# A change to a kernel

A Trainium2 kernel in raw Bass. Each change is traced through the code before it is run; then its result is given, and at the end why.

## The inputs

From the reference program:

~~~python
kernel_name = 'mk_recurrent_d1_jaxref_r8_78caa7'
~~~

The reference program's inputs, by name, type and shape:

~~~text
L0_attn_hidden_states: float32 [2, 1024, 512]
L0_attn_in_proj_w: float32 [10304, 512]
L0_attn_conv_weight: float32 [6144, 4]
L0_attn_conv_bias: float32 [6144]
L0_attn_dt_bias: float32 [64]
L0_attn_A_log: float32 [64]
L0_attn_D: float32 [64]
L0_attn_norm_weight: float32 [4096]
L0_attn_out_proj_w: float32 [512, 4096]
L0_ffn_lora_A: float32 [8, 16, 512]
L0_ffn_lora_B: float32 [8, 512, 16]
L0_ffn_W: float32 [512, 512]
L0_ffn_bias: float32 [512]
L0_ffn_lora_weights: float32 [8]
~~~

## The kernel

This version passes the check below. Parts that the changes do not touch are left out, as marked.

~~~python
from contextlib import ExitStack
import concourse.bass as bass
from concourse import mybir
F32 = mybir.dt.float32
F32R = mybir.dt.float32r
ALU = mybir.AluOpType
ACT = mybir.ActivationFunctionType
P = 128
SQ = 32
BATCH, SEQ, DM = 2, 1024, 512
HEADS, HD, NS, GROUPS, TAPS = 64, 64, 128, 8, 4
INNER = HEADS * HD
GC = INNER // GROUPS
GH = HEADS // GROUPS
CONV = INNER + 2 * GROUPS * NS
KT = DM // P
XT = GC // P
MT = XT + 2
TT = XT + 1
QUADS = P // SQ
BLK = 512
NCH = SEQ // P
CPB = BLK // P
# ... lines 24 to 30 left out
N = NB * CPB
TOK = BATCH * NCH
# ... lines 33 to 37 left out
TAIL = N - CPB
AHEAD = (N - 1, N - 3, N - 2)
# ... lines 40 to 42 left out
    def wait_ge(self, sem, n):
        if n > self.passed.get(sem.name, 0):
            self.passed[sem.name] = n
            self.engine.wait_ge(sem, n)
def batch(i):
    return i // (NCH * GROUPS)
def group(i):
    return i // NCH
def inner(i):
    return (NCH - 1) * (i // NCH) + min(i % NCH, NCH - 2) + 1
# ... lines 53 to 58 left out
def decayed(i):
    return (NCH - 2) * (i // NCH) + min(i % NCH, NCH - 3) + 1
# ... lines 61 to 64 left out
def conv_early(i):
    nb, r = i // CPB + 1, i % CPB
    return nb * MT + 2 * r - 1 if r and nb < NB else None
def conv_late(i):
    nb, r = i // CPB + 1, i % CPB
    return nb * MT + 2 * r if r < CPB - 1 and nb < NB else None
def taps_done(k):
    return (TAPS - 1) * (k + 1)
def tile_of(k):
    nb, at = divmod(k, MT)
# ... lines 75 to 88 left out
def heads_bc(ap, n=HD):
    return ap.unsqueeze(2).to_broadcast([P, GH, n])
def by_head(ap):
    return ap.rearrange("p (h c) -> p h c", h=GH)
def build(nc, hidden, w_in_t, conv_w, conv_b, dt_bias, a_log, d_skip, norm_w, w_out_t,
          lora_a, lora_b_t, w_ffn_t, ffn_bias, lora_w, out):
    ctx = ExitStack()
    with ctx:
# ... lines 97 to 118 left out
        wout_hi = sb("wout_hi", [P, XT, DM], F32R)
# ... lines 120 to 125 left out
        xw = sb("xw", [P, GC])
        squares = sb("squares", [P, QUADS, TT, SQ])
        x_tok = [sb(f"x_tok{i}", [P, QUADS, XT, SQ]) for i in range(2)]
        b_tok = [sb(f"b_tok{i}", [P, NS]) for i in range(2)]
        square = sb("square", [P, GC])
        square_sum = sb("square_sum", [P, P])
# ... lines 132 to 135 left out
        state = [sb(f"state{i}", [NS, GC]) for i in range(2)]
        prefix_dt = sb("prefix_dt", [P, NCH, P])
        total_bc = sb("total_bc", [P, NCH * HEADS])
# ... lines 139 to 152 left out
        mean_square = sb("mean_square", [P, 2])
        rstd_col = sb("rstd_col", [P, 2])
        half = sb("half", [P, 1])
        eps = sb("eps", [P, 1])
# ... lines 157 to 160 left out
        turned_x, ps_g = bank("turned_x"), bank("ps_g")
        ps_gate, ps_out, ps_y, ps_s = bank("ps_gate"), bank("ps_out"), bank("ps_y"), bank("ps_s")
        turned = [turned_x, ps_g]
        S = {name: sem(name) for name in """
            lora_par par eye loraw lora_b stat mv var half rstd norm turn_x hi lo
            wffn landed_ffn landed_dt mm_ffn ffn_wl ffn_wh ffn_lo biased ffn_copy ffn_act landed_bias ffn_st0 ffn_st1 ffn_st2 ffn_st3
            nega mm_dt z absz e u negc lnu ru cru dt da dexp zero estart dstart pfx mm_pt pt
            st_decays10 st_decays11 st_decays00 st_decays01 st_totals10 st_totals11 st_totals00 st_totals01
            st_prefix0 st_prefix1 landed_totals0 landed_totals1
# ... lines 170 to 178 left out
        landed_tok = [S["landed_tok0"], S["landed_tok1"]]
        landed_x = [sem(f"landed_x{c}") for c in range(NCH)]
        landed_prefix = [sem(f"landed_prefix{c}") for c in range(NCH)]
# ... lines 182 to 188 left out
        landed_totals = [S["landed_totals0"], S["landed_totals1"]]
# ... lines 190 to 202 left out
        def staged(at, cols):
            return stage[at][:, 0:KT * cols].rearrange("p (t c) -> p t c", t=KT)
# ... lines 205 to 215 left out
        def decay_room(i):
            if i in AHEAD:
                at = AHEAD.index(i)
                return stage[1][:, GH * P:] if at == 0 else stage[0][:, (at - 1) * GH * P:at * GH * P]
            return decay[i % 3][:, :]
        def last_room(i):
            return last[AHEAD.index(i)] if i in AHEAD else last[0]
        def decays_landed(i):
            return (landed_ahead[AHEAD.index(i)], 16) if i in AHEAD else (landed_decay[i % 3], 16 * (i // 3 + 1))
        def lasts(i):
            return (S["last_ahead"], AHEAD.index(i)) if i in AHEAD else (S["last"], inner(i))
# ... lines 227 to 242 left out
        def x_of(tokens):
            return tokens[:, :, :, :].rearrange("p a t i -> p t a i")
# ... lines 245 to 262 left out
        def _(e):
# ... lines 264 to 275 left out
            def rate_totals(q):
                b, j = RATES[q]
                first = j * CPB
# ... lines 279 to 298 left out
            def fetch_conv_x(g):
                at = 0 if g == 0 else 1
# ... lines 301 to 304 left out
            def fetch_conv_bc(g):
# ... lines 306 to 308 left out
                for i in range(2):
                    e.dma_start(staged(1, 2 * NS)[:, :, i * NS:(i + 1) * NS],
                                in_cols(2 * INNER + (i * GROUPS + g % GROUPS) * NS, NS)).then_inc(landed_stage[1], 16)
            def fetch_gate(g):
# ... lines 313 to 315 left out
                else:
                    w.wait_ge(S["hi_out"], XT * g)
                    w.wait_ge(S["lo_out"], XT * g)
                e.dma_start(staged(0, GC), in_cols(g % GROUPS * GC, GC)).then_inc(landed_stage[0], 16)
# ... lines 320 to 324 left out
            def fetch_decays(i):
                b, c = batch(i), i % NCH
                if i == AHEAD[0]:
                    w.wait_ge(S["hi_cx"], KT * BATCH * GROUPS)
                    w.wait_ge(S["lo_cx"], KT * BATCH * GROUPS)
                    w.wait_ge(S["hi_cbc"], KT * BATCH * GROUPS)
                    w.wait_ge(S["lo_cbc"], KT * BATCH * GROUPS)
                elif i in AHEAD:
                    w.wait_ge(S["hi_out"], XT * BATCH * GROUPS)
                    w.wait_ge(S["lo_out"], XT * BATCH * GROUPS)
                else:
                    w.wait_ge(S["mm_in"], i - 2)
# ... lines 337 to 344 left out
            def fetch_rows(i):
                b, c, k, g = batch(i), i % NCH, later(i) - 1, group(i) % GROUPS
                w.wait_ge(S["mm_in"], i - 1)
# ... lines 348 to 351 left out
            def store_turned(i):
                w.wait_ge(S["turned"], i + 1)
                w.wait_ge(landed_tok[i % 2], 32 * (i // 2))
# ... lines 355 to 358 left out
            def fetch_tokens(i):
                w.wait_ge(S["st_turned"], 16 * QUADS * (i + 1))
                if i >= 2:
                    w.wait_ge(S["dtx"], i - 1)
                    w.wait_ge(S["xw"], inner(i - 2))
                    w.wait_ge(S["mm_u"], inner(i - 2))
                e.dma_start(x_tok[i % 2][:, :, :, :].rearrange("p a t i -> p a (t i)"),
                            turned_d[i % 2, :, :, 0:P]).then_inc(landed_tok[i % 2], 16)
                e.dma_start(b_tok[i % 2][:, :].rearrange("p (a i) -> p a i", i=SQ),
                            turned_d[i % 2, :, :, P:P + SQ]).then_inc(landed_tok[i % 2], 16)
# ... lines 369 to 380 left out
            def reload_prefix(i):
                c = i - TURN
                w.wait_ge(S["dtx"], i)
                w.wait_ge(S["last"], inner(i - 1))
                w.wait_ge(S["sdec"], decayed(i - 2))
                w.wait_ge(st_prefix[c // CPB], 16)
                e.dma_start(prefix_dt[:, c, :], prefix_d[:, c, :]).then_inc(landed_prefix[c], 16)
                w.wait_ge(st_totals[1, c // CPB], 16)
                e.dma_start(total_bc[:, c * HEADS:(c + 1) * HEADS],
                            totals_d[1, c].partition_broadcast(P)).then_inc(landed_prefix[c], 16)
            def fetch_last(f):
# ... lines 392 to 396 left out
                elif apart(f):
                    w.wait_ge(S["hi_cx"], KT * BATCH * GROUPS)
                    w.wait_ge(S["lo_cx"], KT * BATCH * GROUPS)
                    w.wait_ge(S["hi_cbc"], KT * BATCH * GROUPS)
                    w.wait_ge(S["lo_cbc"], KT * BATCH * GROUPS)
# ... lines 402 to 404 left out
                for st in ffn_st:
                    w.wait_ge(st, 16 * TOK // CPB)
# ... lines 407 to 409 left out
            def store(f):
                b, c = f // NCH, f % NCH
                w.wait_ge(S["fin2"], f + 1)
                w.wait_ge(S["osum"], N if f == TOK - 1 else 0)
# ... lines 414 to 421 left out
            for i in range(2):
                e.dma_start(dt_raw[:, :, i * HEADS:(i + 1) * HEADS],
                            in_cols(INNER + CONV, HEADS)).then_inc(S["landed_dt"], 16)
# ... lines 425 to 429 left out
            for s in range(STEPS):
# ... lines 431 to 433 left out
                if t is not None:
                    b, c = token(t)
                    w.wait_ge(S["biased"], t + 1)
# ... lines 437 to 449 left out
                if s == 23:
                    store_turned(0)
                    fetch_tokens(0)
            for i in range(N + DRAIN):
                f = finished(i)
                g, at = divmod(i, NCH)
                left = BATCH * GROUPS - 1 - g
                if i + 1 <= TAIL:
                    fetch_decays(i + 1)
                if i == TAIL - 6:
                    fetch_decays(AHEAD[0])
                if i == TAIL - 2:
                    fetch_decays(AHEAD[1])
                    fetch_decays(AHEAD[2])
                if 0 <= i - TURN < NCH:
                    reload_prefix(i)
                    blk, r = divmod(i - TURN, CPB)
                    for c in ((0, 1), (2,), (3,), ())[r]:
                        fetch_normed(blk * CPB + c)
                if i + 1 < N and (i + 1) % NCH:
# ... lines 470 to 475 stand in the diff
                    store(finished(i - 1))
                if f is not None and f <= NCH:
                    fetch_last(f)
# ... lines 479 to 492 stand in the diff
                w.wait_ge(st_decays[b, j], 16)
                w.wait_ge(st_totals[b, j], 16)
                w.wait_ge(st_rows[b, j], 16)
            for st in ffn_st:
                w.wait_ge(st, 16 * TOK // CPB)
            w.wait_ge(S["st_turned"], 16 * QUADS * N)
            for j in range(NBLK):
                w.wait_ge(st_prefix[j], 16)
        @block.scalar
        def _(e):
            w = Waits(e)
            def split_hi(hi, raw, tiles, done):
                for t in tiles:
                    e.activation(hi[:, t, :], raw[:, t, :], ACT.Copy).then_inc(done, 1)
            def split_gate(g, tiles):
                w.wait_ge(landed_stage[0], 32 + 32 * g)
                for t in tiles:
                    w.wait_ge(S["mm_gate"], NCH * g - CPB + t + 1 if g > 0 else 0)
                    e.activation(wgate_hi[:, :, chunk_cols(t)], staged(0, GC)[:, :, chunk_cols(t)],
                                 ACT.Copy).then_inc(S["hi_gate"], 1)
            def split_conv_x(g, tiles):
# ... lines 514 to 518 left out
                split_hi(wconv_hi[:, :, 0:GC], staged(0 if g == 0 else 1, GC), tiles, S["hi_cx"])
            def split_conv_bc(g, tiles):
# ... lines 521 to 523 left out
                split_hi(wconv_hi[:, :, GC:], staged(1, 2 * NS), tiles, S["hi_cbc"])
            def conv(k):
                nb, m, blk, tile = tile_of(k)
                ps, acc = ps_conv[k % 2], xc[nb % 2][:, m, :]
                tap = convw_sb[:, tile, TAPS - 1:TAPS]
                w.wait_ge(S["mm_conv"], k + 1)
                if blk == 0:
                    w.wait_ge(S["edge_sum"], (TAPS - 1) * (nb // NBLK))
                    e.activation(tails[:, m, :], ps[:, BLK - TAPS + 1:], ACT.Copy).then_inc(S["tail"], 1)
                w.wait_ge(S["par"], 128)
                if nb == 0:
                    w.wait_ge(S["ffn_wh"], KT)
                    w.wait_ge(S["ffn_lo"], KT)
                elif nb == 1:
                    w.wait_ge(S["biased"], TOK)
                else:
                    w.wait_ge(S["mm_in"], CPB * (nb - 1))
                    w.wait_ge(S["skip"], CPB * (nb - 1))
                first = 0
                if blk:
                    first = TAPS - 1
                    w.wait_ge(S["edge_sum"], (TAPS - 1) * (nb // NBLK + 1))
                    for c in range(first):
                        e.activation(acc[:, c:c + 1], ps[:, c:c + 1], ACT.Identity, bias=edge[:, m, c:c + 1], scale=tap)
                e.activation(acc[:, first:], ps[:, first:], ACT.Identity, bias=convb_sb[:, tile, 0:1],
                             scale=tap).then_inc(S["tap0"], 1)
            def silu(k):
                nb, m, blk, tile = tile_of(k)
                w.wait_ge(S["taps"], taps_done(k))
                e.activation(xc[nb % 2][:, m, :], xc[nb % 2][:, m, :], ACT.Silu).then_inc(S["silu"], 1)
            def rate(q, part):
                b, j = RATES[q]
                zs, es, us, ds = rate_rooms(q)
                if part == 0:
# ... lines 558 to 561 left out
                    if q == 3:
                        w.wait_ge(S["turn_x"], TOK)
                    w.wait_ge(S["z"], q)
                    e.activation(zs, ps_out[:, :], ACT.Identity,
                                 bias=dtb_sb[:, 0:1]).then_inc(S["z"], 1)
# ... lines 567 to 569 left out
                elif part == 2:
# ... lines 571 to 577 left out
                    e.activation(us, ds, ACT.Exp, scale=-1.0).then_inc(S["ru"], 1)
# ... lines 579 to 581 left out
                elif part == 5:
# ... lines 583 to 586 left out
                    e.activation(prefix_dt[:, j * CPB:(j + 1) * CPB, :],
                                 ps_s[:, :].rearrange("p (c i) -> p c i", i=P), ACT.Copy).then_inc(S["pt"], 1)
# ... lines 589 to 597 left out
            for dst, src in [(dtb_sb[0:HEADS, :], dt_bias), (dtb_sb[HEADS:P, :], dt_bias),
                             (nega_sb[0:HEADS, :], a_log), (nega_sb[HEADS:P, :], a_log),
# ... lines 600 to 602 left out
            def gate_silu(k):
                w.wait_ge(S["mm_gate"], k + 1)
                w.wait_ge(S["yg"], k - CPB + 1 if k >= CPB else 0)
                if k < CPB:
                    w.wait_ge(ffn_st[k], 16 * TOK // CPB)
                e.activation(gate_slot(k), turns(gate_bank(k)), ACT.Silu).then_inc(S["sgate"], 1)
            for s in range(STEPS):
# ... lines 610 to 613 left out
                if 1 <= s <= TOK and s != NORM_AHEAD:
                    norm_hi(s - 1)
                if s == 3:
                    norm_hi(s)
                    for t in range(KT):
                        w.wait_ge(S["ffn_wl"], t + 1)
                        e.activation(wout_hi[:, t, :], ffn_raw[:, t, :], ACT.Copy).then_inc(S["ffn_wh"], 1)
# ... lines 621 to 623 left out
                if CONV_AT < s <= CONV_AT + MT:
                    conv(s - 1 - CONV_AT)
                t = linear_at(s - 1)
                if t is not None:
                    w.wait_ge(S["mm_ffn"], KT + t + 1)
                    w.wait_ge(S["biased"], t - 1)
# ... lines 630 to 639 left out
                for k in {0: (0, 1, 2), 1: (3,), 2: (4, 5)}.get(s - GATE_AT, ()):
                    silu(k)
# ... lines 642 to 650 left out
            def seed(i):
                w.wait_ge(S["skip"], i + 1)
                w.wait_ge(S["lo2"], i if i <= TAIL else i - 1)
                w.wait_ge(S["sgate"], CPB if i < TAIL else N)
                e.activation(y_bank(i)[:, :], skip[:, :], ACT.Copy).then_inc(S["seed"], 1)
            steps = prefix_dt[:, :, :].rearrange("p c i -> p (c i)")
            for i in range(N + DRAIN):
                m, u = i - 1, i - DRAIN
                g, at = divmod(i, NCH)
# ... lines 660 to 678 stand in the diff
                        w.wait_ge(S["pt"], 3 + at // CPB)
                    else:
                        w.wait_ge(landed_prefix[at], 32)
                    w.wait_ge(S["mm_in"], i - 1)
                    first = at * P + HEADS + g % GROUPS * GH
                    for h in range(GH):
# ... lines 685 to 690 stand in the diff
                    if m == 0:
                        w.wait_ge(S["mm_pt"], 2)
# ... lines 693 to 712 stand in the diff
                        w.wait_ge(S["par"], 128)
                        for t in range(XT):
                            tile = g % GROUPS * XT + t
                            e.activation(staged(0, DM)[:, t, :], staged(0, DM)[:, t, :], ACT.Copy,
# ... lines 717 to 723 stand in the diff
                f = finished(i)
                if f is not None:
                    factor, _, landed = last_rooms(f)
                    w.wait_ge(landed, 32 * landings(f))
                    e.activation(factor, factor, ACT.Silu).then_inc(S["ffn_act"], 1)
        @block.vector
        def _(e):
            w = Waits(e)
            def stats_of(t):
# ... lines 733 to 739 left out
                e.tensor_scalar(rstd[:, c:c + 1], mean_var[:, c, 1:2], EPS, None, ALU.add).then_inc(S["var"], 1)
            def norm_apply(t):
# ... lines 742 to 744 left out
                e.tensor_scalar(buf, buf, mean_var[:, c, 0:1], rstd[:, c:c + 1], ALU.subtract,
                                ALU.mult).then_inc(S["norm"], 1)
# ... lines 747 to 756 left out
            def taps(k):
                nb, m, blk, tile = tile_of(k)
                ps, acc = ps_conv[k % 2], xc[nb % 2][:, m, :]
                w.wait_ge(S["tap0"], k + 1)
                for d in range(1, TAPS):
                    w.wait_ge(S["taps"], taps_done(k - 1) + d - 1 if d > 1 else 0)
                    e.scalar_tensor_tensor(acc[:, d:], ps[:, 0:BLK - d], convw_sb[:, tile, TAPS - 1 - d:TAPS - d],
                                           acc[:, d:], ALU.mult, ALU.add).then_inc(S["taps"], 1)
            def turn(i):
                nb = i // CPB
                w.wait_ge(S["silu"], max(conv_no(nb, t) for t in range(TT)) + 1)
                w.wait_ge(S["st_turned"], 16 * QUADS * i)
                e.transpose(squares[:, :, :, :].rearrange("p b t i -> p t b i"),
                            xc[nb % 2][:, 0:TT, block_cols(i % NCH)].rearrange("p t (b j) -> p t b j", j=SQ)
                            ).then_inc(S["turned"], 1)
            def rate(q, part):
                b, j = RATES[q]
                zs, es, us, ds = rate_rooms(q)
                heads = slice(0, HEADS)
                def starts(buf):
                    return buf.rearrange("p (c i) -> p c i", i=P)[heads, :, 0:1]
                if part == 1:
# ... lines 779 to 781 left out
                    e.scalar_tensor_tensor(es, zs, -1.0, zs, ALU.mult, ALU.min).then_inc(S["absz"], 1)
                elif part == 2:
                    w.wait_ge(S["e"], q + 1)
                    e.tensor_scalar(us, es, 1.0, None, ALU.add).then_inc(S["u"], 1)
                    w.wait_ge(S["u"], q + 1)
                    e.scalar_tensor_tensor(es, us, -1.0, es, ALU.add, ALU.subtract).then_inc(S["negc"], 1)
                elif part == 3:
                    w.wait_ge(S["ru"], q + 1)
                    e.tensor_tensor(es, es, us, ALU.mult).then_inc(S["cru"], 1)
# ... lines 791 to 794 left out
                    e.scalar_tensor_tensor(ds, zs, 0.0, ds, ALU.max, ALU.add).then_inc(S["dt"], 1)
                    w.wait_ge(S["dt"], 2 * q + 2)
                    w.wait_ge(S["nega"], 3)
                    e.tensor_scalar(us, ds, nega_sb[:, 0:1], EXP_ZERO, ALU.mult, ALU.max).then_inc(S["da"], 1)
                elif part == 4:
# ... lines 800 to 807 left out
                    e.tensor_tensor_scan(ds[heads, :], es[heads, :], zs[heads, :], 0.0, ALU.mult,
                                         ALU.add).then_inc(S["pfx"], 1)
            for s in range(STEPS):
# ... lines 811 to 822 left out
                if s == 1:
                    w.wait_ge(S["lora_par"], 16)
                    e.tensor_scalar(loraw_sb[:, :], loraw_sb[:, :], LORA_SCALE, None, ALU.mult).then_inc(S["loraw"], 1)
                    w.wait_ge(S["wffn"], 32)
                    w.wait_ge(S["loraw"], 1)
                    e.tensor_scalar(lora_bs_sb, lora_b_sb, loraw_sb[:, 0:1], None, ALU.mult).then_inc(S["lora_b"], 1)
                if s == 3:
                    w.wait_ge(S["landed_ffn"], 16)
                    for t in range(KT):
                        w.wait_ge(S["mm_ffn"], t + 1)
                        e.tensor_tensor(ffn_raw[:, t, :], ffn_raw[:, t, :], lora_bank(t)[:, :],
                                        ALU.add).then_inc(S["ffn_wl"], 1)
# ... lines 835 to 840 left out
                if s == 6:
                    w.wait_ge(S["nega"], 2)
                    e.tensor_scalar(nega_sb[:, :], nega_sb[:, :], -1.0, None, ALU.mult).then_inc(S["nega"], 1)
# ... lines 844 to 846 left out
                if CONV_AT < s <= CONV_AT + MT:
                    taps(s - 1 - CONV_AT)
# ... lines 849 to 853 left out
            def fin(f, sums):
                acc = out_sum[:, f % NCH, :]
                factor, addend, _ = last_rooms(f)
                w.wait_ge(S["osum"], sums)
                w.wait_ge(S["ffn_act"], f + 1)
                e.tensor_tensor(acc, acc, factor, ALU.mult).then_inc(S["fin1"], 1)
                w.wait_ge(S["fin1"], f + 1)
                w.wait_ge(S["fin2"], f)
                e.tensor_tensor(acc, acc, addend, ALU.add).then_inc(S["fin2"], 1)
            def fin_in_place(u, f):
                acc = out_sum[:, f % NCH, :]
                w.wait_ge(S["osum"], u - NCH + 1)
                e.scalar_tensor_tensor(ps_out[:, :], ps_out[:, :], rstd_col[:, u % 2:u % 2 + 1], acc, ALU.mult,
                                       ALU.add).then_inc(S["osum"], 1)
            def fin_rest(u, f):
                acc = out_sum[:, f % NCH, :]
                factor, addend, _ = last_rooms(f)
                w.wait_ge(S["osum"], u + 1)
                w.wait_ge(S["ffn_act"], f + 1)
                e.tensor_tensor(ps_out[:, :], ps_out[:, :], factor, ALU.mult).then_inc(S["fin1"], 1)
                w.wait_ge(S["fin1"], f + 1)
                w.wait_ge(S["fin2"], f)
                e.tensor_tensor(acc, ps_out[:, :], addend, ALU.add).then_inc(S["fin2"], 1)
            def step_sizes(i):
                g = group(i) % GROUPS
                return prefix_dt[:, i % NCH, HEADS + g * GH:HEADS + (g + 1) * GH]
            def scan(i):
                d = decay_room(i)
                w.wait_ge(*decays_landed(i))
# ... lines 883 to 888 stand in the diff
                    if i in AHEAD:
                        w.wait_ge(landed_prefix[i % NCH], 32)
                    e.tensor_tensor(last_room(i)[:, :, :], by_head(d)[:, :, P - 1:P].to_broadcast([P, GH, 2]),
                                    step_sizes(i).unsqueeze(2).to_broadcast([P, GH, 2]),
                                    ALU.mult).then_inc(lasts(i)[0], 1)
            def mixing_matrix(i):
                u, d = i - DRAIN, decay_room(i)
                w.wait_ge(*scanned(i))
                w.wait_ge(S["mm_g"], i + 1)
                w.wait_ge(S["var2"], u + 1 if u >= 0 else 0)
                if i < N - 1:
                    w.wait_ge(*lasts(i))
                else:
# ... lines 902 to 920 stand in the diff
                        w.wait_ge(S["pt"], 3 + c // CPB)
                        w.wait_ge(landed_totals[c // CPB], 16)
                    else:
# ... lines 924 to 929 stand in the diff
                    new = state[(group(m) + cm) % 2]
                    w.wait_ge(S["mm_u"], inner(m))
                    w.wait_ge(S["sdec"], decayed(m - 1) if m > 0 else 0)
                    if cm > 0:
                        e.tensor_tensor(new[:, :], ps_s[:, :], new[:, :], ALU.add).then_inc(S["state"], 1)
                    else:
                        w.wait_ge(S["mm_in"], m - 1)
                        e.tensor_copy(new[:, :], ps_s[:, :]).then_inc(S["state"], 1)
                if 0 <= m < N:
# ... lines 939 to 946 stand in the diff
                    acc, scale = out_sum[:, u % NCH, :], rstd_col[:, u % 2:u % 2 + 1]
                    if u < N - 1:
                        w.wait_ge(S["mm_out"], u + 1)
                        w.wait_ge(S["rstd2"], u + 1)
                    if group(u) % GROUPS == 0:
                        if batch(u) > 0:
                            w.wait_ge(S["stored"], 16 * (u % NCH + 1))
                        e.tensor_scalar(acc, ps_out[:, :], scale, None, ALU.mult).then_inc(S["osum"], 1)
                    elif u == N - 1:
                        factor = last_rooms(TOK - 1)[0]
                        fin(TOK - 1, u - NCH + 1)
                        w.wait_ge(S["mm_out"], u + 1)
                        w.wait_ge(S["rstd2"], u + 1)
                        e.scalar_tensor_tensor(factor, ps_out[:, :], scale, factor, ALU.mult,
                                               ALU.mult).then_inc(S["last_out"], 1)
                        w.wait_ge(S["last_out"], 1)
                        w.wait_ge(S["fin2"], TOK)
                        e.tensor_tensor(acc, acc, factor, ALU.add).then_inc(S["osum"], 1)
                    elif finished(i) is not None and in_place(finished(i)):
                        fin_in_place(u, finished(i))
                    else:
                        w.wait_ge(S["osum"], u - NCH + 1)
# ... lines 969 to 974 stand in the diff
                    e.tensor_tensor(ynt_lo[:, :, :], turns(y_bank(m)), ynt_hi[:, :, :].bitcast(F32),
                                    ALU.subtract).then_inc(S["lo2"], 1)
                f = finished(i)
                if f is not None and in_place(f):
                    fin_rest(u, f)
                if u == N - 2:
                    fin(f, u + 1)
                if i < N and conv_early(i) is not None:
                    taps(conv_early(i))
                if i <= TAIL:
# ... lines 985 to 990 stand in the diff
            def split_lo(lo, raw, hi, tiles, done):
                for t in tiles:
                    e.tensor_tensor(lo[:, t, :], raw[:, t, :], hi[:, t, :].bitcast(F32), ALU.subtract).then_inc(done, 1)
            def split_gate(g, tiles):
                for t in tiles:
                    cols = chunk_cols(t)
                    w.wait_ge(S["hi_gate"], XT * g + t + 1)
                    e.tensor_tensor(wgate_lo[:, :, cols], staged(0, GC)[:, :, cols], wgate_hi[:, :, cols].bitcast(F32),
                                    ALU.subtract).then_inc(S["lo_gate"], 1)
            def split_conv_x(g, tiles):
                for t in tiles:
                    w.wait_ge(S["hi_cx"], KT * g + t + 1)
                    split_lo(wconv_lo[:, :, 0:GC], staged(0 if g == 0 else 1, GC), wconv_hi[:, :, 0:GC], [t], S["lo_cx"])
            def split_conv_bc(g, tiles):
                for t in tiles:
                    w.wait_ge(S["hi_cbc"], KT * g + t + 1)
                    split_lo(wconv_lo[:, :, GC:], staged(1, 2 * NS), wconv_hi[:, :, GC:], [t], S["lo_cbc"])
            def split_out(g, tiles):
                for t in tiles:
                    w.wait_ge(S["hi_out"], XT * g + t + 1)
                    split_lo(wout_lo, staged(0, DM), wout_hi, [t], S["lo_out"])
            def edges(g):
                tiles = slice(g % GROUPS * MT, (g % GROUPS + 1) * MT)
                w.wait_ge(S["tail"], MT * (g + 1))
                w.wait_ge(S["tap0"], MT * (2 * g + 1))
                w.wait_ge(S["par"], 128)
                for d in range(TAPS - 1, 0, -1):
                    w.wait_ge(S["edge_sum"], (TAPS - 1) * g + TAPS - 1 - d)
                    e.tensor_tensor(edge_in[:, :, 0:d], tails[:, :, TAPS - 1 - d:],
                                    convw_sb[:, tiles, TAPS - 1 - d:TAPS - d].to_broadcast([P, MT, d]),
                                    ALU.mult).then_inc(S["edge_in"], 1)
                    w.wait_ge(S["edge_in"], (TAPS - 1) * g + TAPS - d)
                    before = convb_sb[:, tiles, :].to_broadcast([P, MT, d]) if d == TAPS - 1 else edge[:, :, 0:d]
                    e.tensor_tensor(edge[:, :, 0:d], edge_in[:, :, 0:d], before,
                                    ALU.add).then_inc(S["edge_sum"], 1)
            def norm_rstd(t):
                c = token(t)[1]
                w.wait_ge(S["var"], t + 1)
                w.wait_ge(S["half"], 1)
                e.tensor_tensor(rstd[:, c:c + 1], rstd[:, c:c + 1], half[:, :], ALU.pow).then_inc(S["rstd"], 1)
            def fin_multiply(f):
# ... lines 1032 to 1034 left out
                w.wait_ge(S["osum"], (b * GROUPS + GROUPS - 1) * NCH + c + 1)
                w.wait_ge(S["ffn_act"], f + 1)
                e.tensor_tensor(acc, acc, factor, ALU.mult).then_inc(S["fin1"], 1)
            def fin_add(f):
# ... lines 1039 to 1041 left out
                e.tensor_tensor(acc, acc, last_rooms(f)[1], ALU.add).then_inc(S["fin2"], 1)
            e.memset(eye8[:, :, :], 0.0).then_inc(S["eye"], 1)
            w.wait_ge(S["eye"], 1)
            e.affine_select(out=eye8[:, :, :], in_=eye8[:, :, :], compare_op=ALU.not_equal, fill=1.0, base=0,
                            pattern=[[0, GH], [-1, P]], channel_multiplier=1).then_inc(S["eye"], 1)
            e.memset(ones[:, :], 1.0).then_inc(S["eye"], 1)
            e.memset(half[:, :], -0.5).then_inc(S["half"], 1)
            e.memset(eps[:, :], EPS).then_inc(S["half"], 1)
            for s in range(STEPS):
                if s == NORM_AHEAD:
                    for t in range(KT):
                        w.wait_ge(S["ffn_wl"], t + 1)
                        w.wait_ge(S["ffn_wh"], t + 1)
                        split_lo(wout_lo, ffn_raw, wout_hi, [t], S["ffn_lo"])
                if s <= NORM_AHEAD:
                    norm_rstd(s)
                if NORM_AHEAD <= s < TOK - 1:
# ... lines 1059 to 1065 left out
                if t is not None:
# ... lines 1067 to 1069 left out
                    e.tensor_tensor(ffn_out[t % CPB], ffn_room[t % 2][:, :], bias_sb, ALU.add).then_inc(S["biased"], 1)
                if 6 <= s < 6 + KT:
                    split_conv_x(0, [s - 6])
                if 10 <= s < 10 + KT:
                    split_conv_bc(0, [s - 10])
                if 17 <= s < 17 + XT:
                    split_gate(0, [s - 17])
            def left_of_state(i):
                k = later(i) - 1
                w.wait_ge(landed_rows[k % 2], 16 * (k // 2 + 1))
                w.wait_ge(S["silu"], conv_no(i // CPB, XT + 1) + 1)
# ... lines 1081 to 1089 stand in the diff
                    w.wait_ge(S["par"], 128)
                    w.wait_ge(S["seed"], i)
                    w.wait_ge(S["biased"], TOK)
# ... lines 1093 to 1098 stand in the diff
                    if at == 1:
                        if g == 0:
                            w.wait_ge(S["last"], inner(i))
                        split_out(g, range(XT))
                    if at == 3 and left:
                        split_conv_x(g + 1, range(KT))
                    if at == 4 and left:
                        split_gate(g + 1, (0, 1))
                    if at == 5 and left:
# ... lines 1108 to 1143 stand in the diff
        @block.tensor
        def _(e):
            w = Waits(e)
            def halves(ps, a, b):
                e.matmul(ps[0:HD, :], a[:, 0:HD], b, start=True, stop=True, skip_group_check=True)
                return e.matmul(ps[HD:, :], a[:, HD:], b, start=True, stop=True, skip_group_check=True)
            def passes(ps, a, b, n, second, third, done):
                (a_hi, a_lo), (b_hi_, b_lo_) = a, b
# ... lines 1152 to 1173 left out
            def lora(tiles):
                for t in tiles:
                    e.matmul(lora_bank(t)[:, :], lora_a_sb[:, t * P:(t + 1) * P], lora_bs_sb, start=True,
                             stop=True).then_inc(S["mm_ffn"], 1)
            def conv(k):
                nb, m, blk, tile = tile_of(k)
                g = nb // NBLK
                ready = NCH + (blk + 1) * CPB
                if m < XT:
                    w.wait_ge(S["hi_cx"], KT * (g + 1))
                else:
                    w.wait_ge(S["hi_cbc"], KT * (g + 1))
                w.wait_ge(S["hi"], ready)
                if nb >= NB // 2:
                    w.wait_ge(landed_xn[blk], 32 * CPB)
                def w_lo_ready():
                    w.wait_ge(S["lo_cx"] if m < XT else S["lo_cbc"], KT * (g + 1))
                def xn_lo_ready():
                    w.wait_ge(S["lo"], ready)
                w.wait_ge(S["taps"], taps_done(k - 2))
                passes(ps_conv[k % 2][:, :], weights(wconv_hi, wconv_lo, chunk_cols(m)),
                       xn_cols(slice(blk * BLK, (blk + 1) * BLK)), KT, w_lo_ready, xn_lo_ready, S["mm_conv"])
            def rate(q, part):
                b, j = RATES[q]
                if part == 0:
# ... lines 1199 to 1202 left out
                    passes(ps_out[:, :], (lambda t: dt_hi[:, t, :], lambda t: dt_lo[:, t, :]),
                           xn_cols(slice(j * BLK, (j + 1) * BLK)), KT,
                           lambda: w.wait_ge(S["lo_dt"], KT), lambda: w.wait_ge(S["lo"], ready), S["mm_dt"])
                elif part == 5:
                    ds = rate_rooms(q)[3]
                    w.wait_ge(S["pfx"], q + 1)
                    w.wait_ge(S["pt"], q)
# ... lines 1210 to 1212 left out
            def gate(k):
                t, blk, group_no = k % XT, k // XT % NBLK, k // NCH
                w.wait_ge(S["ffn_copy"], TOK if k > 0 else TOK - 1)
                w.wait_ge(S["sgate"], k if k > CPB else k - 1)
                w.wait_ge(S["hi_gate"], XT * group_no + t + 1)
                w.wait_ge(S["hi"], TOK if k >= XT else NCH + CPB)
                w.wait_ge(S["lo"], TOK if k >= XT else NCH + CPB)
# ... lines 1220 to 1224 left out
            for s in range(STEPS):
# ... lines 1226 to 1240 left out
                if t is not None:
# ... lines 1242 to 1245 left out
                    passes((ps_y if t % 2 == 0 else ps_gate)[:, :], xn_cols(chunk_cols(c)),
                           weights(wout_hi, wout_lo, slice(0, DM)), KT,
                           lambda: w.wait_ge(S["lo"], t + 1), lambda: w.wait_ge(S["ffn_lo"], KT), S["mm_ffn"])
# ... lines 1249 to 1255 left out
            def sum_squares(u):
                w.wait_ge(S["eye"], 3)
                w.wait_ge(S["sum2"], u + 1)
                w.wait_ge(S["M"], min(u + DRAIN, N))
                halves(ps_g[:, 2 * P:2 * P + 1], square_sum[:, :], ones[:, :]).then_inc(S["mm_ssq"], 1)
# ... lines 1261 to 1264 left out
            def output(u):
                gu = group(u)
                w.wait_ge(S["z"], len(RATES))
                w.wait_ge(S["osum"], u)
# ... lines 1269 to 1272 left out
                w.wait_ge(S["hi_out"], XT * (gu + 1))
                passes(ps_out[:, :], (lambda t: ynt_hi[:, t, :], lambda t: ynt_lo[:, t, :]),
                       weights(wout_hi, wout_lo, slice(0, DM)), XT, lambda: yn_lo_ready(u),
                       lambda: w.wait_ge(S["lo_out"], XT * (gu + 1)), S["mm_out"])
            for i in range(N + DRAIN):
                m, u = i - 1, i - DRAIN
                xb, cc = xc[i // CPB % 2], block_cols(i % NCH)
                cm, gm = m % NCH, group(m)
                if 0 <= u and i <= TAIL:
                    output(u)
                if 0 <= m < N:
# ... lines 1284 to 1286 left out
                    w.wait_ge(S["seed"], m + 1)
                    if cm > 0:
                        w.wait_ge(S["state"], inner(m - 1))
# ... lines 1290 to 1358 left out
~~~

## The check

Each version is built for the chip and then run in the instruction-level simulator with its race detector on. The run must end, and the outputs must be finite and agree with the reference within bounds. A version can fail by a data race, a semaphore race, a deadlock, NaN or inf, wrong values, a read of memory that it has not written, or a refusal by the build. The simulator fills memory that was never written with NaN and refuses most reads of bytes that still belong to an earlier tile. The race detector takes semaphore waits and drains, with what follows from them, as order. Queue order serves between TensorE's matmuls and transposes, except in the row-tile case below; on another engine it does not order a compute instruction's write after an earlier compute instruction's read, whatever the distance. It also counts as data races, when nothing orders them, two engines on one PSUM bank and 32-partition quadrant, reads included; two matmuls from different row tiles of one tiling mode into one bank and quadrant; and two Pool instructions in which different Q7 cores both read or both write the same 16 partitions, the cores being counted from each operand's start partition. A wait on an engine's compute instruction covers its earlier compute instructions. Most reads of SBUF or PSUM bytes last written under another tensor's name are refused, padding included.

## Change 1, to the kernel above

~~~diff
--- before.py
+++ after.py
@@ -470,6 +470,7 @@
                     fetch_rows(i + 1)
                 if i + 1 < N:
                     store_turned(i + 1)
+                    fetch_tokens(i + 1)
                 if f is not None and f > NCH:
                     fetch_last(f)
                 if i > 0 and finished(i - 1) is not None:
@@ -479,14 +480,12 @@
                 if i < N and left:
                     if at == 2:
                         fetch_gate(g + 1)
-                    if at == 3:
+                    if at == 4:
                         fetch_conv_bc(g + 1)
-                    if at == 5 and left > 1:
+                    if at == 6 and left > 1:
                         fetch_conv_x(g + 2)
-                    if at == 6:
+                    if at == 7:
                         fetch_out(g + 1)
-                if i + 1 < N:
-                    fetch_tokens(i + 1)
             store(TOK - 1)
             w.wait_ge(S["stored"], 16 * TOK)
             for b, j in RATES:
@@ -660,19 +659,6 @@
                 left = BATCH * GROUPS - 1 - g
                 if 0 <= m < N and conv_late(m) is not None:
                     conv(conv_late(m))
-                if u >= 0:
-                    w.wait_ge(S["mm_ssq"], u + 1)
-                    w.wait_ge(S["rstd2"], u - 1)
-                    w.wait_ge(S["half"], 2)
-                    e.activation(mean_square[:, u % 2:u % 2 + 1], ps_g[:, 2 * P:2 * P + 1], ACT.Identity, bias=eps[:, :],
-                                 scale=1.0 / GC).then_inc(S["var2"], 1)
-                if 0 <= m < N and conv_late(m) is not None:
-                    silu(conv_late(m))
-                if i < N and at == 1:
-                    w.wait_ge(S["scaled"], XT * (g + 1))
-                    w.wait_ge(S["mm_ffn"], KT + TOK)
-                    w.wait_ge(S["mm_out"], NCH * g)
-                    split_hi(wout_hi, staged(0, DM), range(XT), S["hi_out"])
                 if i < N:
                     w.wait_ge(landed_tok[i % 2], 32 * (i // 2 + 1))
                     if batch(i) == 0:
@@ -685,6 +671,8 @@
                         scaled = e.activation(dtx[i % 2][:, h * HD:(h + 1) * HD].rearrange("p (a i) -> p a i", i=SQ),
                                               head_of(x_tok[i % 2], h), ACT.Copy, scale=steps[:, first + h:first + h + 1])
                     scaled.then_inc(S["dtx"], 1)
+                if 0 <= m < N and conv_late(m) is not None:
+                    silu(conv_late(m))
                 if 0 <= m < N:
                     w.wait_ge(S["mm_in"], m + 1)
                     w.wait_ge(S["sum2"], m)
@@ -693,20 +681,32 @@
                         w.wait_ge(S["dstart"], 2)
                         w.wait_ge(st_rows[1, 1], 16)
                     e.activation(square[:, :], y_bank(m)[:, :], ACT.Square).then_inc(S["square"], 1)
-                if i < N and conv_early(i) is not None:
-                    conv(conv_early(i))
+                if u >= 0:
+                    w.wait_ge(S["mm_ssq"], u + 1)
+                    w.wait_ge(S["rstd2"], u - 1)
+                    w.wait_ge(S["half"], 2)
+                    e.activation(mean_square[:, u % 2:u % 2 + 1], ps_g[:, 2 * P:2 * P + 1], ACT.Identity, bias=eps[:, :],
+                                 scale=1.0 / GC).then_inc(S["var2"], 1)
                 if 0 <= m < N:
                     w.wait_ge(S["yg"], m + 1)
                     w.wait_ge(S["mm_out"], m)
                     w.wait_ge(S["mm_dt"], len(RATES))
                     e.activation(ynt_hi[:, :, :], turns(y_bank(m)), ACT.Copy).then_inc(S["hi2"], 1)
+                if i < N and conv_early(i) is not None:
+                    conv(conv_early(i))
+                if i < N:
+                    seed(i)
+                if i < N and at == 1:
+                    w.wait_ge(S["scaled"], XT * (g + 1))
+                    w.wait_ge(S["mm_ffn"], KT + TOK)
+                    w.wait_ge(S["mm_out"], NCH * g)
+                    split_hi(wout_hi, staged(0, DM), range(XT), S["hi_out"])
                 for k in gated(i):
                     gate_silu(k)
                 if i < N:
-                    seed(i)
                     if at == 3 and left:
                         split_gate(g + 1, (0, 1))
-                    if at == 5 and left:
+                    if at == 4 and left:
                         split_gate(g + 1, (2, 3))
                     if at == 0:
                         w.wait_ge(landed_stage[0], 48 + 32 * g)
@@ -717,7 +717,7 @@
                                          scale=normw_sb[:, tile:tile + 1]).then_inc(S["scaled"], 1)
                     if at == 2 and left:
                         split_conv_x(g + 1, range(KT))
-                    if at == 4 and left:
+                    if at == 5 and left:
                         split_conv_bc(g + 1, range(KT))
                     if conv_early(i) is not None:
                         silu(conv_early(i))
@@ -883,6 +883,8 @@
                 w.wait_ge(S["eye"], 2)
                 e.tensor_tensor_scan(d, d, eye8[:, :, :].rearrange("p h i -> p (h i)"), 0.0,
                                      ALU.mult, ALU.add).then_inc(scanned(i)[0], 1)
+            def last_factors(i):
+                d = decay_room(i)
                 if i % NCH < NCH - 1:
                     w.wait_ge(*scanned(i))
                     w.wait_ge(S["xw"], inner(i) - 1 if i <= TAIL else 0)
@@ -902,19 +904,9 @@
                     w.wait_ge(S["last"], inner(TAIL))
                 e.tensor_tensor(by_head(d), by_head(d), ps_g[:, P:2 * P].unsqueeze(1).to_broadcast([P, GH, P]),
                                 ALU.mult).then_inc(S["M"], 1)
-            def scale_x(i):
-                w.wait_ge(landed_tok[i % 2], 32 * (i // 2 + 1))
-                w.wait_ge(*lasts(i))
-                w.wait_ge(S["biased"], TOK)
-                w.wait_ge(S["mm_u"], inner(i) - 1)
-                weight = last_room(i)[:, :, :].rearrange("p (t h) a -> p t (h a)", t=XT)
-                e.tensor_tensor(xw[:, :].rearrange("p (t a i) -> p t a i", t=XT, a=QUADS), x_of(x_tok[i % 2]),
-                                weight.unsqueeze(3).to_broadcast([P, XT, QUADS, SQ]), ALU.mult).then_inc(S["xw"], 1)
             for i in range(N + DRAIN):
                 m, u = i - 1, i - DRAIN
                 cm = m % NCH
-                if 0 <= m < N and conv_late(m) is not None:
-                    taps(conv_late(m))
                 if i < N:
                     b, c = batch(i), i % NCH
                     if b == 0:
@@ -924,6 +916,11 @@
                         w.wait_ge(landed_prefix[c], 32)
                     if i <= TAIL:
                         scan(i)
+                if 0 <= m < N and conv_late(m) is not None:
+                    taps(conv_late(m))
+                if i < N:
+                    if i <= TAIL:
+                        last_factors(i)
                     if i + 1 < N:
                         turn(i + 1)
                 if 0 <= m < N and cm < NCH - 1:
@@ -939,8 +936,6 @@
                     w.wait_ge(S["square"], m + 1)
                     w.wait_ge(S["sgate"], m // CPB * CPB + CPB)
                     e.tensor_tensor(turns(y_bank(m)), turns(y_bank(m)), gate_of(m), ALU.mult).then_inc(S["yg"], 1)
-                if i < N and i % NCH < NCH - 1:
-                    scale_x(i)
                 if TAIL < i < N:
                     mixing_matrix(i)
                 if u >= 0:
@@ -969,6 +964,7 @@
                         e.scalar_tensor_tensor(acc, ps_out[:, :], scale, acc, ALU.mult, ALU.add).then_inc(S["osum"], 1)
                 if TAIL - 3 < i < TAIL:
                     scan(AHEAD[i - TAIL + 3])
+                    last_factors(AHEAD[i - TAIL + 3])
                 if 0 <= m < N:
                     w.wait_ge(S["hi2"], m + 1)
                     w.wait_ge(S["mm_out"], m)
@@ -985,6 +981,7 @@
                     mixing_matrix(i)
                 if i == TAIL - 4:
                     scan(N - 1)
+                    last_factors(N - 1)
         @block.gpsimd
         def _(e):
             w = Waits(e)
@@ -1081,9 +1078,21 @@
                 e.tensor_tensor(cpre[k % 2][:, :, :], cpre[k % 2][:, :, :],
                                 xc[i // CPB % 2][:, XT + 1, block_cols(i % NCH)].unsqueeze(1).to_broadcast(
                                     [P, GH, P]), ALU.mult).then_inc(S["cpre"], 1)
+            def scale_x(i):
+                w.wait_ge(landed_tok[i % 2], 32 * (i // 2 + 1))
+                w.wait_ge(*lasts(i))
+                w.wait_ge(S["biased"], TOK)
+                w.wait_ge(S["mm_u"], inner(i) - 1)
+                weight = last_room(i)[:, :, :].rearrange("p (t h) a -> p t (h a)", t=XT)
+                e.tensor_tensor(xw[:, :].rearrange("p (t a i) -> p t a i", t=XT, a=QUADS), x_of(x_tok[i % 2]),
+                                weight.unsqueeze(3).to_broadcast([P, XT, QUADS, SQ]), ALU.mult).then_inc(S["xw"], 1)
             for i in range(N + DRAIN):
                 m, u = i - 1, i - DRAIN
                 f = finished(i)
+                if i < N and i % NCH == 0:
+                    edges(group(i))
+                if i < N and i % NCH > 0:
+                    left_of_state(i)
                 if i < N:
                     nb, gi = i // CPB, group(i) % GROUPS
                     w.wait_ge(S["silu"], max(conv_no(nb, t) for t in range(XT)) + 1)
@@ -1093,6 +1102,34 @@
                     e.tensor_tensor(turns(skip), xc[nb % 2][:, 0:XT, block_cols(i % NCH)],
                                     dskip_sb[:, gi * XT:(gi + 1) * XT].unsqueeze(2).to_broadcast([P, XT, P]),
                                     ALU.mult).then_inc(S["skip"], 1)
+                if 0 <= m < N:
+                    bm, cm, gm = batch(m), m % NCH, group(m) % GROUPS
+                    w.wait_ge(S["square"], m + 1)
+                    e.tensor_tensor(square[:, 0:2 * P], square[:, 0:2 * P], square[:, 2 * P:], ALU.add).then_inc(S["sum1"], 1)
+                if u >= 0:
+                    col = slice(u % 2, u % 2 + 1)
+                    w.wait_ge(S["var2"], u + 1)
+                    w.wait_ge(S["osum"], u - 1)
+                    e.tensor_tensor(rstd_col[:, col], mean_square[:, col], half[:, :], ALU.pow).then_inc(S["rstd2"], 1)
+                if 0 <= m < N:
+                    w.wait_ge(S["sum1"], m + 1)
+                    w.wait_ge(S["mm_ssq"], m)
+                    e.tensor_tensor(square_sum[:, :], square[:, 0:P], square[:, P:2 * P], ALU.add).then_inc(S["sum2"], 1)
+                    if cm < NCH - 2:
+                        new, dec = state[(group(m) + cm) % 2], state[(group(m) + cm + 1) % 2]
+                        w.wait_ge(S["state"], inner(m))
+                        if bm == 0:
+                            w.wait_ge(S["pt"], 3 + (cm + 1) // CPB)
+                            w.wait_ge(landed_totals[(cm + 1) // CPB], 16)
+                        else:
+                            w.wait_ge(landed_prefix[cm + 1], 32)
+                        w.wait_ge(S["mm_in"], m + 1 if cm > 0 else m)
+                        w.wait_ge(S["sdec"], decayed(m - 1) if m > 0 else 0)
+                        first = (cm + 1) * HEADS + gm * GH
+                        e.tensor_tensor(by_head(dec[:, :]), by_head(new[:, :]), heads_bc(total_bc[:, first:first + GH]),
+                                        ALU.mult).then_inc(S["sdec"], 1)
+                if i < N and i % NCH < NCH - 1:
+                    scale_x(i)
                 if i < N:
                     g, at = divmod(i, NCH)
                     left = BATCH * GROUPS - 1 - g
@@ -1108,36 +1145,6 @@
                         split_conv_bc(g + 1, range(KT))
                     if at == 6 and left:
                         split_gate(g + 1, (2, 3))
-                if i < N and i % NCH > 0:
-                    left_of_state(i)
-                if 0 <= m < N:
-                    bm, cm, gm = batch(m), m % NCH, group(m) % GROUPS
-                    w.wait_ge(S["square"], m + 1)
-                    e.tensor_tensor(square[:, 0:2 * P], square[:, 0:2 * P], square[:, 2 * P:], ALU.add).then_inc(S["sum1"], 1)
-                    w.wait_ge(S["sum1"], m + 1)
-                    w.wait_ge(S["mm_ssq"], m)
-                    e.tensor_tensor(square_sum[:, :], square[:, 0:P], square[:, P:2 * P], ALU.add).then_inc(S["sum2"], 1)
-                if u >= 0:
-                    col = slice(u % 2, u % 2 + 1)
-                    w.wait_ge(S["var2"], u + 1)
-                    w.wait_ge(S["osum"], u - 1)
-                    e.tensor_tensor(rstd_col[:, col], mean_square[:, col], half[:, :], ALU.pow).then_inc(S["rstd2"], 1)
-                if 0 <= m < N:
-                    if cm < NCH - 2:
-                        new, dec = state[(group(m) + cm) % 2], state[(group(m) + cm + 1) % 2]
-                        w.wait_ge(S["state"], inner(m))
-                        if bm == 0:
-                            w.wait_ge(S["pt"], 3 + (cm + 1) // CPB)
-                            w.wait_ge(landed_totals[(cm + 1) // CPB], 16)
-                        else:
-                            w.wait_ge(landed_prefix[cm + 1], 32)
-                        w.wait_ge(S["mm_in"], m + 1 if cm > 0 else m)
-                        w.wait_ge(S["sdec"], decayed(m - 1) if m > 0 else 0)
-                        first = (cm + 1) * HEADS + gm * GH
-                        e.tensor_tensor(by_head(dec[:, :]), by_head(new[:, :]), heads_bc(total_bc[:, first:first + GH]),
-                                        ALU.mult).then_inc(S["sdec"], 1)
-                if i < N and i % NCH == 0:
-                    edges(group(i))
                 if f is not None and not on_vector(f):
                     fin_multiply(f)
                     fin_add(f)
~~~

### Trace

1. The hunks, in order.
 - Sync: `fetch_tokens(i + 1)` moves to just after `store_turned(i + 1)`. `fetch_conv_bc`, `fetch_conv_x` and `fetch_out` go from at 3/5/6 to 4/6/7 (`stage[0]`, `stage[1]`).
 - Scalar: the `var2` read of `ps_g`, the late `silu` and `split_hi(wout_hi...)` move later. `conv(conv_early(i))` now follows `hi2`. `seed(i)` moves from after the `gated(i)` loop to before it. `split_gate(g + 1, (2, 3))` goes from at 5 to 4, `split_conv_bc` from 4 to 5.
 - Vector: `scan` loses its tail to `last_factors`, late `taps` come after `scan`, and `scale_x` leaves (`last`, `xw`).
 - Pool: `scale_x` arrives. `edges` and `left_of_state` move to the front. Sums, `rstd2` and `sdec` move before the splits.

2. Constants. GC = 4096/8 = 512, XT = 4, MT = 6, NCH = 8, CPB = 4. Sixteen groups of eight chunks give N = 128, in agreement with `BATCH * GROUPS` in the final waits. TAIL = 124. `sum_squares(u)` waits for M `u + DRAIN`; the DRAIN line is left out.

3. Sync. Does the earlier `fetch_tokens(i + 1)` block anything it needs? It waits for `st_turned` 64*(i+2), `dtx` i, `xw` inner(i-1) and `mm_u` inner(i-1). These come from turn(i+1), early in Vector iteration i, and from work of chunk i-1. `x_tok[(i+1) % 2]` was last read by dtx(i-1) and scale_x(i-1), both covered, the second now through Pool's `xw` increment. Nothing in that list needs the fetches now placed behind it.

4. Staging. Bc for g+1 is fetched at 4, after Scalar's `split_conv_x` at 2 and Pool's at 3. Scalar splits it at 5, Pool at 5. Conv_x for g+2 is fetched at 6. At i = 118 = TAIL-6, `fetch_decays(AHEAD[0])` waits for `hi_cbc` 64, which iteration 117 supplies. `fetch_out` at 7 follows Pool's `split_gate` (2, 3) at 6. The counts fit, although the waits inside some fetch functions are left out.

5. `scale_x` on Pool. Its operands `xw`, `x_tok` and `last` (or its AHEAD rooms) are SBUF, which Pool may use; no PSUM enters. The next `last_factors(i)` waits for `xw` inner(i)-1, so scale_x(i-1) has finished reading `last`. The read of `last` waits for `lasts(i)`, and `xw` is rewritten only after `mm_u` inner(i)-1. Each read has its writer's wait.

6. Could Pool now wait in a ring? Before scale_x(i) it runs sum1(m) (needs square(m)), rstd2(u) (needs var2(u)), sum2(m), and sdec(m) (needs state(m)). The old Vector order put scale_x(i) after state(m) and yg(m), and yg(m) needed square(m), which followed var2(u) on Scalar. So those conditions already preceded `xw`. `left_of_state(i)` adds `landed_rows`, whose fetch waits only for `mm_in` i-1. No ring appears here.

7. `var2` after square(m). Vector's mixing_matrix(i) waits for `var2` u+1 and reads `ps_g`. square(m) needs mm_in(m), fed by M(m) from the iteration before. Scalar's read and Vector's read of the `ps_g` bank stay ordered by that wait and by M ahead of `mm_ssq`. Tensor's placement of the g matmul is left out.

8. `edges(g)` at the start of iteration 8g. It needs `tail` 6(g+1) and `tap0` 6(2g+1). The last tile of block 2g, tile 5, is conv_early(8g-1), in Scalar iteration 8g-1. The consumer conv_late(8g) runs in Scalar iteration 8g+1. That is met.

9. `seed(i)` against `gate_silu`. Seed holds `w.wait_ge(S["sgate"], CPB if i < TAIL else N)`. For i = 0 the threshold is 4, and at a middle trip such as i = 60 it stays 4, passed long ago. At i = 124 it becomes 128. Where is the 128th `sgate` increment?

10. The only printed increment is in `gate_silu(k)`, one per k, and Tensor's `w.wait_ge(S["sgate"], k if k > CPB else k - 1)` fits one per k, so 128 needs gate_silu(127). That call waits for `yg` k-CPB+1 = 124, meaning yg(123). Vector emits yg(123) after `w.wait_ge(S["square"], m + 1)` = 124. square(123) is issued on Scalar at m = 123, that is in iteration i = 124. In iteration 123 or earlier gate_silu(127) would block Scalar ahead of the square it waits for, so in the code that passed it stands in iteration 124 or later.

11. Can `gated(i)`, whose definition is left out, put it later than 124? yg(124) waits for `sgate` 124//4*4+4 = 128, and Scalar's ynt_hi in iteration 125 waits for `yg` 125 before that iteration's gate loop. So gate_silu(127) must be in iteration 124. The old order there was the gate loop, then `seed(124)`: 128 was reached first.

12. New order in iteration 124: square(123), ynt_hi(123), `seed(124)`, then `for k in gated(i)`. Seed waits for `sgate` >= 128 while gate_silu(127), its only source, is behind it on the same Scalar queue. `Waits.passed` cannot skip it: an earlier wait on `sgate` by this engine asked for only 4. Even a later placement of gate_silu(127) would leave it behind this seed.

13. `split_gate(g + 1, (2, 3))` at 4 needs `mm_gate` 8g+8. By the same reasoning gate_silu(8g+7) lies in iteration 8g+4, ahead of the split on Scalar, so the matmul is complete. This one closes.

14. Weighing. The moved `scale_x`, the moved fetches and the splits have their waits. The moved `seed` does not survive the switch of its threshold at TAIL: Scalar should stop in iteration 124 waiting for an increment it alone would issue later. Tensor's y of chunk 124 needs that seed, so everything else stops too. No race was found ahead of it. The forecast is a hang, on every schedule.

Verdict before the run: it deadlocks (chance of passing: 3 in 100).

### Result

The version deadlocked.

~~~text
DeadlockException: Deadlock detected!
simulate(): machine quiescent with 22 timeline(s) still parked — deadlock:
  core 0 I-11291: parked on SemWait { wait: SyncWait { sync_type: semaphore, id: 209, ant_name: Some("s_mm_u"), wait_mode: sem_ge_imm, wait_value: Some(110), wait_reg: None }, receive_overhead_ns: 11 }
  core 0 I-14587: parked on SemWait { wait: SyncWait { sync_type: semaphore, id: 123, ant_name: Some("s_ffn_act"), wait_mode: sem_ge_imm, wait_value: Some(11), wait_reg: None }, receive_overhead_ns: 35 }
  core 0 I-2339: parked on SemWait { wait: SyncWait { sync_type: semaphore, id: 208, ant_name: Some("s_mm_in"), wait_mode: sem_ge_imm, wait_value: Some(125), wait_reg: None }, receive_overhead_ns: 0 }
  core 0 I-24826: parked on SemWait { wait: SyncWait { sync_type: semaphore, id: 210, ant_name: Some("s_seed"), wait_mode: sem_ge_imm, wait_value: Some(125), wait_reg: None }, receive_overhead_ns: 12 }
  core 0 I-7035: parked on SemWait { wait: SyncWait { sync_type: semaphore, id: 207, ant_name: Some("s_sgate"), wait_mode: sem_ge_imm, wait_value: Some(128), wait_reg: None }, receive_overhead_ns: 8 }
[cut]
~~~

## Trying a fix

Steps 9 to 12 of the trace found this fault. The parked `s_sgate` wait for 128 is `seed(124)`, now ahead of gate_silu(127) on Scalar; the `s_seed` wait for 125 is Tensor's `m + 1` at m = 124. The message is cut after five of 22 parked timelines.

~~~diff
--- before.py
+++ after.py
@@ -695,5 +695,5 @@
                 if i < N and conv_early(i) is not None:
                     conv(conv_early(i))
-                if i < N:
+                if i < N and i != TAIL:
                     seed(i)
                 if i < N and at == 1:
@@ -704,4 +704,6 @@
                 for k in gated(i):
                     gate_silu(k)
+                if i == TAIL:
+                    seed(i)
                 if i < N:
                     if at == 3 and left:
~~~

Only the seed at TAIL, where the threshold becomes N, returns behind the gate loop, so the 128th `sgate` increment precedes it as in the passing kernel. Every other seed keeps its early place, and seeds 125 to 127 find 128 already passed. The wait that likely guards the gate bank stays whole. The printed waits after iteration 124 show no ring, but the failed run never exercised that tail, and the left-out Tensor order may hide a race there. Chance of passing: 86 in 100.

The patched version passed the check.

The pass confirms that `seed(124)` behind the gate loop ends the deadlock; the patched version was not run on a chip. The patch cures the fault and adds no wait. It gives up the early place of that one seed. The others, 125 to 127 included, stay early, and the run covers the tail that the failed run did not reach. That the wait guards the gate bank stays a guess at left-out lines.

## Why change 1 failed

The deciding rule is that one engine's instructions run in order: the Trainium skill's PSUM page makes ScalarE's queue strict FIFO, so an instruction held on a semaphore also holds every instruction behind it, one that would raise that semaphore included. The thresholds come from the code. Before change 1, `seed(i)` stood after `for k in gated(i)`, so the last gate came first. The semaphore can never reach 128 in the failing order, so a chip would hang too (not run).

The trace in hindsight. The forecast was right. Steps 9 to 12 decided it, and they hold: the threshold's jump to 128, the `yg` arithmetic that pins gate_silu(127) to iteration 124, and the new order there.

Step 6's "whose fetch waits only for `mm_in` i-1" rests on left-out lines, since four lines of `fetch_rows` follow that wait unprinted. Steps 4 and 7 also lean on left-out fetch and matmul lines, as they say. The patched version's pass settles in the simulator the open doubts on the moved `scale_x`, fetches and sums, all of which it keeps.

To carry over. When an instruction with a wait is moved earlier on one engine's queue, evaluate its threshold in every branch, the last trips included, and check that the increments it needs are not issued later on that same queue and do not depend, through other engines, on an instruction that is.
